# A change to a kernel

A Trainium2 kernel in raw Bass. Each change is traced through the code before it is run; then its result is given, and at the end why.

## The inputs

From the reference program:

~~~python
kernel_name = 'mk_seq_postln_d1_jaxref_r8_24fc2b'
~~~

The reference program's inputs, by name, type and shape:

~~~text
L0_attn_x: float32 [8, 512, 128]
L0_attn_norm_w: float32 [128]
L0_attn_in_proj_w: float32 [512, 128]
L0_attn_conv_w: float32 [256, 1, 4]
L0_attn_conv_b: float32 [256]
L0_attn_x_proj_w: float32 [96, 256]
L0_attn_dt_proj_w: float32 [256, 64]
L0_attn_dt_proj_b: float32 [256]
L0_attn_A_log: float32 [256, 16]
L0_attn_D: float32 [256]
L0_attn_out_proj_w: float32 [128, 256]
L0_ffn_w_gate: int32 [384, 128]
L0_ffn_w_up: int32 [384, 128]
L0_ffn_w_down: int32 [128, 384]
~~~

## The kernel

This version passes the check below. Parts that the changes do not touch are left out, as marked.

~~~python
import concourse.bass as bass
from concourse import mybir
from contextlib import ExitStack
def mamba_swiglu_postln(nc, x, norm_w, in_w, conv_w, conv_b, xp_w, dt_w, dt_b, a_log, d_skip, out_w,
                        gate_w, up_w, down_w, out):
    f32, f32r, i32 = mybir.dt.float32, mybir.dt.float32r, mybir.dt.int32
    ALU, ACT, AX = mybir.AluOpType, mybir.ActivationFunctionType, mybir.AxisListType
    P = 128
    B, T, M = x.shape
    TILES = T // P
    DI = out_w.shape[1]
    HALVES = DI // P
    NS = a_log.shape[1]
    R = dt_w.shape[1]
    TAPS = conv_w.shape[2]
    NL = 4
    DB = P // NL
    BLOCKS = P // DB
    CHUNKS = NS // NL
    QUADS = HALVES * CHUNKS
    GROUPS = BLOCKS * QUADS
    HID = gate_w.shape[0] // P
    XB = R + NS
    XC = XB + NS
    WSCALE = 1.0 / 127.0
    SILU2 = WSCALE * WSCALE * WSCALE / 2
    EPS = 1e-5
    DECAYS = 3
    ctx = ExitStack()
    with ctx:
        def sb(name, shape, dt=f32):
            return ctx.enter_context(nc.sbuf_tensor(name, shape, dt))
        def pair(name, shape, dt=f32):
            return [sb(f"{name}{i}", shape, dt) for i in range(2)]
        def pb(name):
            return ctx.enter_context(nc.psum_tensor(name, [P, T], f32))
        def sem(name):
            return ctx.enter_context(nc.semaphore(name))
        tap_t = sb("tap_t", [M, HALVES, TAPS, P])
        res_t = sb("res_t", [M, HALVES, P])
# ... lines 41 to 47 left out
        nw = sb("nw", [M, 1])
        cw = sb("cw", [P, HALVES, TAPS])
        cb = sb("cb", [P, HALVES])
        dtb = sb("dtb", [P, HALVES])
        dsk = sb("dsk", [P, HALVES])
        a_exp = sb("a_exp", [P, CHUNKS * HALVES * BLOCKS])
        a_neg = sb("a_neg", [P, CHUNKS * HALVES * BLOCKS])
        ident = sb("ident", [P, P])
# ... lines 56 to 63 left out
        h_t = sb("h_t", [M, TAPS - 1 + T])
        z_abs, z_pos, z_e, z_wm, z_ln = [sb(f"z_{n}", [P, HALVES, T]) for n in ("abs", "pos", "e", "wm", "ln")]
        z_w, delta, du = z_abs, z_ln, z_wm
        xd = pair("xd", [XC, T])
        u = pair("u_", [P, HALVES, T])
        sres = pair("sres", [P, HALVES, T])
        delta_rep = sb("delta_rep", [P, HALVES, BLOCKS, T])
        du_rep = sb("du_rep", [P, HALVES, BLOCKS, T])
        b_rep = pair("b_rep", [P, CHUNKS, T])
# ... lines 73 to 86 left out
        in_raw = cut(P, 2 * HALVES * M).rearrange("p (c m) -> p c m", m=M)
        xp_raw, dt_raw = cut(XC, DI), cut(P, HALVES * R).rearrange("p (h r) -> p h r", r=R)
# ... lines 89 to 106 left out
        x1 = sb("x1", [P, TILES, M])
# ... lines 108 to 118 left out
        decay_ps = [pb(f"decay_ps{i}") for i in range(DECAYS)]
        c_ps = pb("c_ps")
        y_ps = pb("y_ps")
# ... lines 122 to 124 left out
        ld_in = sem("ld_in")
        ld_xp = sem("ld_xp")
        ld_cw = sem("ld_cw")
        ld_vec = sem("ld_vec")
        ld_out = sem("ld_out")
        ld_ffn = sem("ld_ffn")
        consts0 = sem("consts0")
        ident_ready = sem("ident_ready")
        consts = sem("consts")
        pad_ready = sem("pad_ready")
        in_scaled = sem("in_scaled")
        wt_turned = sem("wt_turned")
        wt_taken = sem("wt_taken")
        ffn_float = sem("ffn_float")
        al_sorted = sem("al_sorted")
        a_exped = sem("a_exped")
        a_ready = sem("a_ready")
# ... lines 142 to 144 left out
        rs_ready = sem("rs_ready")
# ... lines 146 to 148 left out
        z_step = sem("z_step")
        wm_ready = sem("wm_ready")
        ln_ready = sem("ln_ready")
        soft_step = sem("soft_step")
        delta_ready = sem("delta_ready")
        du_ready = sem("du_ready")
        delta_in = [sem(f"delta_in{h}") for h in range(HALVES)]
        du_in = [sem(f"du_in{h}") for h in range(HALVES)]
        decay_ready = sem("decay_ready")
        prod_ready = sem("prod_ready")
        scanned = sem("scanned")
# ... lines 160 to 179 left out
        PLAN = [["C", "S", "h", "xs0", "proj"],
# ... lines 181 to 184 left out
                ["C", "S", "up2", "b0", "b1"],
                ["C", "S", "down0", "down1", "b2", "b3"],
                ["C", "S"]]
        BANK = {"h": 0, "xs0": 1, "proj": 2, "xs1": 0, "res0": 2, "res1": 1, "xd": 0, "z0": 1, "z1": 2, "x1": 0,
                "gate0": 1, "up0": 2, "gate1": 0, "up1": 1, "gate2": 2, "up2": 0, "b0": 1, "b1": 2,
                "down0": 0, "down1": 1, "b2": 2, "b3": 0}
        ALL_JOBS = [name for quad in PLAN for name in quad if name in BANK]
        OUT_JOBS = [n for n in ALL_JOBS if n in ("proj", "x1") or n[:-1] in ("gate", "up", "down")]
        IN_JOBS = [n for n in ALL_JOBS if n not in OUT_JOBS]
        def jobs_of(k):
            return IN_JOBS if k < 1 else OUT_JOBS if k > B - 2 else ALL_JOBS
        class Iteration:
            def __init__(self, k0, ahead=0):
                self.k0, self.ahead = k0, ahead
                self.scan = 0 <= k0 < B
# ... lines 200 to 205 left out
            def count(self, each, batch, n):
                return each * (self.k0 + batch) + n + each * self.ahead
            def wait(self, eng, s, each, batch, n):
                if each * (self.k0 + batch) + n > 0:
                    eng.wait_ge(s, self.count(each, batch, n))
# ... lines 211 to 214 left out
            def wait_full(self, eng, name):
                eng.wait_ge(full[BANK[name]], self.job_count(name)[1])
            def wait_taken(self, eng, name):
                eng.wait_ge(taken[BANK[name]], self.job_count(name)[1])
# ... lines 219 to 222 left out
            def ps(self, name):
                return dense_ps[BANK[name]]
            def take(self, ins, name):
                ins.then_inc(taken[BANK[name]], 1)
        def run(eng, iteration):
            for k in (-1, 0):
                iteration(Iteration(k))
            with eng.Fori(0, (B - 2) // 2) as i:
                for k in (1, 2):
                    iteration(Iteration(k, 2 * i))
            for k in (B - 1, B):
                iteration(Iteration(k))
        block = ctx.enter_context(nc.Block())
        @block.sync
        def _(sp):
            for s in y_free:
                sp.sem_inc(s, 16)
            xv = x.rearrange("b (i t) m -> t (b i) m", t=P)
            sp.dma_start(x_all[:, 0:TILES, :], xv[:, 0:TILES, :]).then_inc(ld_x0, 16)
            sp.dma_start(xp_raw[:, :], xp_w).then_inc(ld_xp, 16)
            sp.dma_start(dt_raw[:, :, :], dt_w.rearrange("(h d) r -> d h r", h=HALVES)).then_inc(ld_xp, 16)
            sp.dma_start(x_all[:, TILES:, :], xv[:, TILES:, :]).then_inc(ld_x, 16)
            sp.dma_start(gate_raw[:, :, :], gate_w.rearrange("(b h) m -> h b m", h=P)).then_inc(ld_ffn, 16)
            sp.dma_start(up_raw[:, :, :], up_w.rearrange("(b h) m -> h b m", h=P)).then_inc(ld_ffn, 16)
            sp.dma_start(down_raw[:, :], down_w).then_inc(ld_ffn, 16)
            y_rows = out.rearrange("b t m -> (b t) m")
            def replicate(dst, src, h, landed):
                for c in range(BLOCKS):
                    rows = src[c * DB:(c + 1) * DB, h, :].unsqueeze(1).broadcast_to([DB, NL, T])
                    sp.dma_start(dst[:, h, c, :], rows).then_inc(landed[h], 16)
            def iteration(it):
                def value(v):
                    return v if isinstance(v, int) else sp.snap(v)
                if it.ins:
                    halves = [value(it.count(HALVES, 1, h + 1)) for h in range(HALVES)]
                if it.outs:
                    done, row = value(it.count(1, -1, 1)), value((it.k0 - 1 + it.ahead) * T)
                if it.ins:
                    sp.wait_ge(delta_ready, halves[0])
                    replicate(delta_rep, delta, 0, delta_in)
                    sp.wait_ge(du_ready, halves[0])
                    replicate(du_rep, du, 0, du_in)
                    sp.wait_ge(du_ready, halves[1])
                    replicate(delta_rep, delta, 1, delta_in)
                    replicate(du_rep, du, 1, du_in)
                if it.outs:
                    rows = y_rows[row:row + T, :] if isinstance(row, int) else y_rows[bass.ds(row, T), :]
                    sp.wait_ge(y_ready, done)
                    sp.dma_start(rows.rearrange("(i t) m -> t i m", t=P), y_out[it.next][:, :, :]
                                 ).then_inc(y_free[it.next], 16)
            run(sp, iteration)
            for s in y_free:
                sp.wait_ge(s, 16 + 16 * (B // 2))
        @block.tensor
        def _(pe):
            mm, turn = pe.matmul, pe.transpose
            pe.wait_ge(ident_ready, 1)
            pe.wait_ge(ld_in, 16)
            for h in range(HALVES):
                last = turn(decay_ps[2][:, h * P:(h + 1) * P], in_raw[:, HALVES + h, :], ident[:, :])
            last.then_inc(wt_turned, 1)
            pe.wait_ge(in_scaled, 1)
            for h in range(HALVES):
                for j in range(TAPS):
                    last = turn(dense_ps[1 + h][:, j * P:(j + 1) * P], in_tap[:, h, j, :], ident[:, :])
            last.then_inc(wt_turned, 1)
            pe.wait_ge(ld_xp, 32)
            for h in range(HALVES):
                turn(c_ps[:, h * P:h * P + XC], xp_raw[:, h * P:(h + 1) * P], ident[0:XC, 0:XC])
                last = turn(c_ps[0:R, (2 + h) * P:(3 + h) * P], dt_raw[:, h, :], ident[:, :])
            last.then_inc(wt_turned, 1)
            def late_weights():
                pe.wait_ge(ld_out, 32)
                pe.wait_ge(al_sorted, 1)
                e = HALVES * BLOCKS
                for q in range(CHUNKS):
                    turn(y_ps[:, q * e:(q + 1) * e], al_q[:, q, :], ident[0:e, 0:e])
                for h in range(HALVES):
                    last = turn(y_ps[:, (1 + h) * P:(2 + h) * P], out_raw[:, h * P:(h + 1) * P], ident[:, :])
                last.then_inc(wt_turned, 1)
                pe.wait_ge(ffn_float, 3)
                pe.wait_ge(wt_taken, 1)
                for ps, w in zip(decay_ps, (lambda b: gate_f[:, b, :], lambda b: up_f[:, b, :],
                                            lambda b: down_f[:, b * P:(b + 1) * P])):
                    for b in range(HID):
                        last = turn(ps[:, b * P:(b + 1) * P], w(b), ident[:, :])
                    last.then_inc(wt_turned, 1)
# ... lines 310 to 324 left out
            def job(it, name):
                ps, kind, n = it.ps(name), name, 0
                if name != "x1" and name[-1].isdigit():
                    kind, n = name[:-1], int(name[-1])
                it.wait_free(pe, name)
                if kind == "h":
                    it.wait(pe, hx_ready, 1, 1, 1)
                    for i in range(TILES):
                        last = turn(ps[:, i * P:(i + 1) * P], hx[:, i, :], ident[:, :])
                elif kind == "xs":
                    if n == 0:
                        it.wait_taken(pe, "h")
                        if it.k0 == -1:
                            pe.wait_ge(pad_ready, 1)
                    for j in range(TAPS):
                        last = mm(ps[:, :], tap_t[:, n, j, :], h_t[:, j:j + T], start=(j == 0), stop=(j == TAPS - 1))
                elif kind == "res":
                    last = mm(ps[:, :], res_t[:, n, :], h_t[:, TAPS - 1:], start=True, stop=True)
                elif kind == "xd":
                    it.wait_taken(pe, "xs0")
                    it.wait_taken(pe, "xs1")
                    for h in range(HALVES):
                        last = mm(ps[0:XC, :], xb_t[:, h, :], u[it.next][:, h, :],
                                  start=(h == 0), stop=(h == HALVES - 1))
                elif kind == "z":
                    it.wait_taken(pe, "xd")
                    last = mm(ps[:, :], dt_t[:, n, :], xd[it.next][0:R, :], start=True, stop=True)
                elif kind == "b":
                    last = mm(ps[:, :], pick[:, n, :], xd[it.next][:, :], start=True, stop=True)
                elif kind == "proj":
                    it.wait(pe, g_ready, HALVES, -1, HALVES)
                    for i in range(TILES):
                        for h in range(HALVES):
                            last = mm(ps[:, i * P:(i + 1) * P], g[:, h, i * P:(i + 1) * P],
                                      out_t[:, h, :], start=(h == 0), stop=(h == HALVES - 1))
                elif kind == "x1":
                    it.wait(pe, x1_ready, 1, -1, 1)
                    for i in range(TILES):
                        last = turn(ps[:, i * P:(i + 1) * P], x1[:, i, :], ident[:, :])
                elif kind in ("gate", "up"):
                    if name == "gate0":
                        it.wait(pe, x1_hi_ready, 1, -1, 1)
                        it.wait_taken(pe, "x1")
                    w = (gate_t if kind == "gate" else up_t)[:, n, :]
                    mm(ps[:, :], w, x1_hi[:, :], start=True, stop=False)
                    last = mm(ps[:, :], w, x1_lo[:, :], start=False, stop=True)
                elif kind == "down":
                    it.wait_taken(pe, f"up{HID - 1}")
                    for i in range(2):
                        for b in range(HID):
                            last = mm(ps[:, i * P:(i + 1) * P], g_act[:, b, (2 * n + i) * P:(2 * n + i + 1) * P],
                                      down_t[:, b, :], start=(b == 0), stop=(b == HID - 1))
                last.then_inc(full[BANK[name]], 1)
            def iteration(it):
                if it.k0 == -1:
                    pe.wait_ge(wt_taken, 3)
                if it.k0 == 0:
                    pe.wait_ge(skip_ready, 1)
                for quad, names in enumerate(PLAN):
                    for name in names:
                        if name == "C":
                            if it.scan:
                                spread_c(it, quad)
                        elif name == "S":
                            if quad > 0 and it.scan:
                                sum_states(it, quad - 1)
                            if quad == 0 and it.outs:
                                sum_states(it, QUADS - 1, -1)
                        elif name in it.names:
                            if name == "b0" and it.k0 == -1:
                                pe.wait_ge(consts, 1)
                            job(it, name)
                    if it.k0 == -1 and quad == 1:
                        late_weights()
            run(pe, iteration)
        @block.scalar
        def _(act):
            A = act.activation
            act.dma_start(in_raw[:, :, :], in_w.rearrange("(c d) m -> d c m", d=P)).then_inc(ld_in, 16)
            act.dma_start(cw[:, :, :], conv_w.rearrange("(h d) o j -> d h (o j)", h=HALVES)).then_inc(ld_cw, 16)
            act.dma_start(nw[:, :], norm_w.rearrange("(m o) -> m o", o=1)).then_inc(ld_vec, 16)
            with nc.allow_non_contiguous_dma(reason="a few vectors, once"):
                for dst, src in ((cb, conv_b), (dtb, dt_b), (dsk, d_skip)):
                    act.dma_start(dst[:, :], src.rearrange("(h d) -> d h", h=HALVES)).then_inc(ld_vec, 16)
            act.dma_start(al_raw[:, :], a_log.rearrange("(b d) n -> b (d n)", d=DB)).then_inc(ld_out, 16)
            act.dma_start(out_raw[:, :], out_w).then_inc(ld_out, 16)
            act.wait_ge(ld_cw, 16)
            A(a_exp[:, 0:1], cw[:, 0, 0:1], ACT.Silu)
            act.wait_ge(ld_vec, 16 * 4)
            def exp_decay(it, n):
                h, q, c = n // (CHUNKS * BLOCKS), n // BLOCKS % CHUNKS, n % BLOCKS
                if n % (CHUNKS * BLOCKS) == 0:
                    it.wait(act, delta_in[h], 16 * BLOCKS, 0, 16 * BLOCKS)
                last = n - DECAYS if n >= DECAYS else (GROUPS - 1 - n) // DECAYS * DECAYS + n - GROUPS
                it.wait(act, scanned, GROUPS, 0, last + 1)
                col = (q * HALVES + h) * BLOCKS + c
                A(decay_ps[n % DECAYS][:, :], delta_rep[:, h, c, :], ACT.Exp, scale=a_neg[:, col:col + 1]
                  ).then_inc(decay_ready, 1)
            def shift_scale(it, mv, mv_ready, ve, nm, ve_ready):
                it.wait(act, mv_ready, 1, -1, 1)
                A(ve[:, :], mv[:, :, 1], ACT.Copy, bias=EPS)
                A(nm[:, :], mv[:, :, 0], ACT.Copy, scale=-1.0).then_inc(ve_ready, 1)
            def normalise(it, dst, r, rs, nmr, shift_ready, ready):
                it.wait(act, shift_ready, 1, -1, 1)
                for i in range(TILES):
                    last = A(dst[:, i, :], r[:, i, :], ACT.Identity, scale=rs[:, i:i + 1], bias=nmr[:, i:i + 1])
                last.then_inc(ready, 1)
            def scale_x(it):
                for i in range(TILES):
                    at = (it.k0 + 1 + it.ahead) * TILES + i
                    xk = x_all[:, at, :] if isinstance(at, int) else x_all[:, bass.ds(at, 1), :]
                    rk = x_rs[:, at:at + 1] if isinstance(at, int) else x_rs[:, bass.ds(at, 1)]
                    last = A(hx[:, i, :], xk, ACT.Copy, scale=rk)
                last.then_inc(hx_ready, 1)
            def dense(it, step):
                if it.ins:
                    if step == 0:
                        if it.k0 < 1:
                            act.wait_ge(rs_ready, it.k0 + 2)
                        scale_x(it)
                    if step == 2:
                        it.wait_full(act, "h")
                        it.take(A(h_t[:, TAPS - 1:], it.ps("h")[:, :], ACT.Copy, scale=nw[:, 0:1]), "h")
                    if step == 10:
                        it.wait(act, g_ready, HALVES, -1, HALVES)
                        for h in range(HALVES):
                            it.wait_full(act, f"xs{h}")
                            it.take(A(u[it.next][:, h, :], it.ps(f"xs{h}")[:, :], ACT.Silu, bias=cb[:, h:h + 1]),
                                    f"xs{h}")
                        for h in range(HALVES):
                            it.wait_full(act, f"res{h}")
                            it.take(A(sres[it.next][:, h, :], it.ps(f"res{h}")[:, :], ACT.Silu), f"res{h}")
                    if step == 13:
                        it.wait_full(act, "xd")
                        it.take(A(xd[it.next][:, :], it.ps("xd")[0:XC, :], ACT.Copy), "xd")
                    if step in (15, 16):
                        h, name = step - 15, f"z{step - 15}"
                        if h == 0:
                            it.wait(act, delta_ready, HALVES, 0, HALVES)
                        it.wait_full(act, name)
                        A(z_abs[:, h, :], it.ps(name)[:, :], ACT.Abs, bias=dtb[:, h:h + 1]).then_inc(z_step, 1)
                        it.take(A(z_pos[:, h, :], it.ps(name)[:, :], ACT.Relu, bias=dtb[:, h:h + 1]), name)
                    if step == 17:
                        it.wait(act, z_step, 4, 1, 2)
                        A(z_e[:, :, :], z_abs[:, :, :], ACT.Exp, scale=-1.0
                          ).then_inc(z_step, 1 if it.k0 > -1 else 2)
                    if step == 18 and it.k0 > -1:
                        it.wait(act, z_step, 4, 1, 3)
                        A(z_w[:, :, :], z_e[:, :, :], ACT.Copy, bias=1.0).then_inc(z_step, 1)
                    if step == 19 and it.k0 > -1:
                        it.wait(act, du_in[1], 16 * BLOCKS, 0, 16 * BLOCKS)
                        it.wait(act, z_step, 4, 1, 4)
                        A(z_wm[:, :, :], z_w[:, :, :], ACT.Copy, bias=-1.0).then_inc(wm_ready, 1)
                    if step == 22:
                        it.wait(act, z_step, 4, 1, 3)
                        it.wait(act, delta_in[1], 16 * BLOCKS, 0, 16 * BLOCKS)
                        A(z_ln[:, :, :], z_e[:, :, :], ACT.Ln, bias=1.0).then_inc(ln_ready, 1)
                    for q, at in enumerate((23, 24, 27, 28)):
                        if step == at:
                            it.wait_full(act, f"b{q}")
                            it.take(A(b_rep[it.next][:, q, :], it.ps(f"b{q}")[:, :], ACT.Copy), f"b{q}")
                if it.outs:
                    if step == 8:
                        shift_scale(it, mv1, mv1_ready, ve1, nm1, ve1_ready)
# ... lines 489 to 492 left out
                        A(x1_hi[:, :], it.ps("x1")[:, :], ACT.Copy).then_inc(x1_hi_ready, 1)
# ... lines 494 to 500 left out
                    if step == 31:
                        act.wait_ge(y_free[it.next], 16 + 16 * ((it.k0 - 1) // 2) + 8 * it.ahead)
                        normalise(it, y_out[it.next], r2, rs2, nmr2, shift2_ready, y_ready)
            def iteration(it):
                if it.scan:
                    exp_decay(it, 0)
                for n in range(GROUPS):
                    if it.scan and n + 1 < GROUPS:
                        exp_decay(it, n + 1)
                    dense(it, n)
                if it.k0 == -1:
                    act.wait_ge(wt_taken, 4)
                    A(a_exp[:, :], y_ps[:, 0:CHUNKS * HALVES * BLOCKS], ACT.Exp).then_inc(a_exped, 1)
                    act.wait_ge(a_ready, 1)
                    act.wait_ge(wt_taken, 7)
            run(act, iteration)
        @block.gpsimd
        def _(pool):
            TT = pool.tensor_tensor
# ... lines 520 to 536 left out
            def late_setup():
                pool.wait_ge(ld_ffn, 48)
                pool.tensor_copy(gate_f[:], gate_raw[:]).then_inc(ffn_float, 1)
                pool.tensor_copy(up_f[:], up_raw[:]).then_inc(ffn_float, 1)
                pool.tensor_copy(down_f[:], down_raw[:]).then_inc(ffn_float, 1)
                pool.wait_ge(ms_ready, 2)
                TT(x_rs[:, TILES:], x_ms[:, TILES:], powm[:, TILES:], ALU.pow).then_inc(rs_ready, 1)
            def multiply(it, quad):
                h, q = quad // CHUNKS, quad % CHUNKS
                it.wait(pool, scanned, GROUPS, 0, BLOCKS * (quad - 1))
                if q == 0:
                    it.wait(pool, du_in[h], 16 * BLOCKS, 0, 16 * BLOCKS)
                if quad == 0:
                    prev = Iteration(it.k0 - 1, it.ahead)
                    prev.wait_taken(pool, "b2")
                    prev.wait_taken(pool, "b3")
                b = b_rep[it.now][:, q, :].unsqueeze(1).broadcast_to([P, BLOCKS, T])
                TT(prod[quad % 2][:, :, :], du_rep[:, h, :, :], b, ALU.mult).then_inc(prod_ready, 1)
# ... lines 555 to 572 left out
            def iteration(it):
                if it.k0 == -1:
                    late_setup()
                    return
                for quad in range(1, QUADS):
                    if it.scan:
                        if it.k0 == 0 and quad == 1:
                            pool.wait_ge(prod_ready, 1)
                        multiply(it, quad)
                    if it.outs and quad == 2:
                        scale_shift(it, ve1, nm1, ve1_ready, rs1, nmr1, rs1_ready, shift1_ready)
                    if it.ins and quad == 5:
                        error(it, 0)
                        error(it, 1)
                    if it.ins and quad == 6:
                        soften(it, 0)
                        scale_u(it, 0)
                    if it.ins and quad == 7:
                        soften(it, 1)
                if it.outs:
                    scale_shift(it, ve2, nm2, ve2_ready, rs2, nmr2, rs2_ready, shift2_ready)
                if it.ins:
                    multiply(Iteration(it.k0 + 1, it.ahead), 0)
                    scale_u(it, 1)
            run(pool, iteration)
        @block.vector
        def _(dve):
            TT, TS, STT = dve.tensor_tensor, dve.tensor_scalar, dve.scalar_tensor_tensor
# ... lines 601 to 615 left out
                    last = TS(in_tap[:, h, j, :], in_raw[:, h, :], cw[:, h, j:j + 1], None, ALU.mult)
            last.then_inc(in_scaled, 1)
            dve.wait_ge(wt_turned, 1)
            dve.tensor_copy(res_t[:, :, :].rearrange("p c d -> p (c d)"), decay_ps[2][:, 0:HALVES * P]
                            ).then_inc(wt_taken, 1)
            dve.wait_ge(wt_turned, 2)
            for h in range(HALVES):
                last = dve.tensor_copy(tap_t[:, h, :, :].rearrange("p c d -> p (c d)"), dense_ps[1 + h][:, :])
            last.then_inc(wt_taken, 1)
            dve.wait_ge(wt_turned, 3)
            dve.tensor_copy(xb_t[:, :, :], c_ps[:, 0:HALVES * P].rearrange("p (h r) -> p h r", h=HALVES)[:, :, 0:XC])
            dve.tensor_copy(dt_t[:, :, :], c_ps[0:R, HALVES * P:2 * HALVES * P].rearrange(
                "p (h d) -> p h d", h=HALVES)).then_inc(wt_taken, 1)
            def late_setup():
                dve.wait_ge(ld_vec, 16 * 4)
                dve.wait_ge(ident_ready, 1)
                for h in range(HALVES):
                    last = TS(skip_t[:, h, :], ident[:, :], dsk[:, h:h + 1], None, ALU.mult)
# ... lines 634 to 642 left out
                for n, (dst, ps) in enumerate(zip((gate_t, up_t, down_t), decay_ps)):
                    dve.wait_ge(wt_turned, 5 + n)
                    dve.tensor_copy(dst[:, :, :].rearrange("p b h -> p (b h)"), ps[:, 0:HID * P]
                                    ).then_inc(wt_taken, 1)
            def soften_first():
                dve.wait_ge(z_step, 4)
                TS(z_wm[:, :, :], z_e[:, :, :], 1.0, -1.0, ALU.add, ALU.add).then_inc(wm_ready, 1)
                dve.wait_ge(wm_ready, 1)
                TT(z_wm[:, :, :], z_e[:, :, :], z_wm[:, :, :], ALU.subtract).then_inc(soft_step, 2)
                dve.wait_ge(ln_ready, 1)
                for h in range(HALVES):
                    TT(z_ln[:, h, :], z_ln[:, h, :], z_pos[:, h, :], ALU.add).then_inc(soft_step, 1)
                    dve.wait_ge(soft_step, 3 + h)
                    TT(delta[:, h, :], z_ln[:, h, :], z_wm[:, h, :], ALU.add).then_inc(delta_ready, 1)
                    dve.wait_ge(delta_ready, h + 1)
                    TT(du[:, h, :], delta[:, h, :], u[0][:, h, :], ALU.mult).then_inc(du_ready, 1)
                dve.wait_ge(a_exped, 1)
                TS(a_neg[:, :], a_exp[:, :], -1.0, None, ALU.mult).then_inc(a_ready, 1)
            def multiply_first():
                dve.wait_ge(du_in[0], 16 * BLOCKS)
                first = Iteration(-1)
                first.wait_taken(dve, "b0")
                for c in range(BLOCKS):
                    last = TT(prod[0][:, c, :], du_rep[:, 0, c, :], b_rep[0][:, 0, :], ALU.mult)
                last.then_inc(prod_ready, 1)
            def scan(it, n):
                it.wait(dve, weighted_ready, QUADS, 0, n // BLOCKS)
                it.wait(dve, decay_ready, GROUPS, 0, n + 1)
                if n % BLOCKS == 0:
                    it.wait(dve, prod_ready, QUADS, 0, n // BLOCKS + 1)
                dve.tensor_tensor_scan(state[:, n % BLOCKS, :], decay_ps[n % DECAYS][:, :],
                                       prod[n // BLOCKS % 2][:, n % BLOCKS, :], 0.0,
                                       ALU.mult, ALU.add).then_inc(scanned, 1)
# ... lines 676 to 685 left out
            def dense(it, step):
                if it.outs:
                    if step == 2:
                        combine(it, 1, -1)
                    if step == 6:
                        it.wait_full(dve, "proj")
                        lo = (it.k0 - 1 + it.ahead) * TILES
                        xk = x_all[:, lo:lo + TILES, :] if isinstance(lo, int) else x_all[:, bass.ds(lo, TILES), :]
                        it.take(STT(out=r1[:, :, :], in0=xk, scalar=2.0,
                                    in1=it.ps("proj")[:, :].rearrange("p (i m) -> p i m", m=M),
                                    op0=ALU.mult, op1=ALU.add), "proj")
                        it.wait_taken(dve, "proj")
                        for i in range(TILES):
                            last = dve.bn_stats(st1[:, i, :], r1[:, i, :])
                        last.then_inc(ln1_step, 1)
                    if step == 7:
                        for i in range(TILES):
                            last = dve.bn_aggr(mv1[:, i, :], st1[:, i, :])
                        last.then_inc(mv1_ready, 1)
                    if step == 16:
                        it.wait(dve, x1_hi_ready, 1, -1, 1)
                        it.take(TT(x1_lo[:, :], it.ps("x1")[:, :], x1_hi[:, :].bitcast(f32), ALU.subtract), "x1")
                if it.scan and step == 18:
                    combine(it, 0, 0)
                if it.outs:
                    for b, (at, then) in enumerate(((19, 20), (20, 21), (22, 23))):
                        if step == then:
                            it.wait_full(dve, f"up{b}")
                            it.wait_taken(dve, f"gate{b}")
                            it.take(TT(g_act[:, b, :], g_act[:, b, :], it.ps(f"up{b}")[:, :], ALU.mult), f"up{b}")
                    for b, (at, then) in enumerate(((19, 20), (20, 21), (22, 23))):
                        if step == at:
                            it.wait(dve, g_th_ready, HID, -1, b + 1)
                            it.take(STT(out=g_act[:, b, :], in0=g_th[:, b % 2, :], scalar=1.0,
                                        in1=it.ps(f"gate{b}")[:, :], op0=ALU.add, op1=ALU.mult), f"gate{b}")
                    if step in (26, 27):
                        n = step - 26
                        it.wait_full(dve, f"down{n}")
                        it.take(STT(out=r2[:, 2 * n:2 * n + 2, :],
                                    in0=it.ps(f"down{n}")[:, 0:2 * M].rearrange("p (i m) -> p i m", m=M),
                                    scalar=SILU2, in1=x1[:, 2 * n:2 * n + 2, :],
                                    op0=ALU.mult, op1=ALU.add), f"down{n}")
                    if step == 27:
                        for n in range(2):
                            it.wait_taken(dve, f"down{n}")
                        for i in range(TILES):
                            last = dve.bn_stats(st2[:, i, :], r2[:, i, :])
                        last.then_inc(ln2_step, 1)
                    if step == 28:
                        for i in range(TILES):
                            last = dve.bn_aggr(mv2[:, i, :], st2[:, i, :])
                        last.then_inc(mv2_ready, 1)
            def iteration(it):
                if it.k0 == -1:
                    late_setup()
                    soften_first()
                    multiply_first()
                    return
                for n in range(GROUPS):
                    if it.outs and n in (7, 28):
                        it.wait(dve, ln1_step if n == 7 else ln2_step, 1, -1, 1)
                    if it.scan:
                        scan(it, n)
                        if n % BLOCKS == BLOCKS - 1:
                            weigh(it, n // BLOCKS)
                    dense(it, n)
            run(dve, iteration)
_NAMES = ["x", "norm_w", "in_proj_w", "conv_w", "conv_b", "x_proj_w", "dt_proj_w", "dt_proj_b", "A_log", "D",
          "out_proj_w"]
_INS = ["L0_attn_" + n for n in _NAMES] + ["L0_ffn_w_gate", "L0_ffn_w_up", "L0_ffn_w_down"]
def kernel(**inputs):
# ... lines 757 to 761 left out
    for name in _INS:
        a = np.ascontiguousarray(inputs[name])
        arrays[name + "_in"] = a
        args.append(nc.dram_tensor(name + "_in", a.shape, mybir.dt.from_np(a.dtype), kind="ExternalInput").ap())
    shape = np.shape(inputs["L0_attn_x"])
    out = nc.dram_tensor("out_dram", shape, mybir.dt.float32, kind="ExternalOutput").ap()
# ... lines 768 to 771 left out
~~~

## The check

Each version is built for the chip and then run in the instruction-level simulator with its race detector on. The run must end, and the outputs must be finite and agree with the reference within bounds. A version can fail by a data race, a semaphore race, a deadlock, NaN or inf, wrong values, a read of memory that it has not written, or a refusal by the build. The simulator fills memory that was never written with NaN and refuses most reads of bytes that still belong to an earlier tile. The race detector takes semaphore waits and drains, with what follows from them, as order. Queue order serves between TensorE's matmuls and transposes, except in the row-tile case below; on another engine it does not order a compute instruction's write after an earlier compute instruction's read, whatever the distance. It also counts as data races, when nothing orders them, two engines on one PSUM bank and 32-partition quadrant, reads included; two matmuls from different row tiles of one tiling mode into one bank and quadrant; and two Pool instructions in which different Q7 cores both read or both write the same 16 partitions, the cores being counted from each operand's start partition. A wait on an engine's compute instruction covers its earlier compute instructions. Most reads of SBUF or PSUM bytes last written under another tensor's name are refused, padding included.

## Change 1, to the kernel above

~~~diff
--- before.py
+++ after.py
@@ -125,6 +125,7 @@
         ld_in = sem("ld_in")
         ld_xp = sem("ld_xp")
         ld_cw = sem("ld_cw")
+        ld_nw = sem("ld_nw")
         ld_vec = sem("ld_vec")
         ld_out = sem("ld_out")
         ld_ffn = sem("ld_ffn")
@@ -149,11 +150,13 @@
         z_step = sem("z_step")
         wm_ready = sem("wm_ready")
         ln_ready = sem("ln_ready")
+        ln0_ready = sem("ln0_ready")
+        head_step = sem("head_step")
         soft_step = sem("soft_step")
         delta_ready = sem("delta_ready")
         du_ready = sem("du_ready")
-        delta_in = [sem(f"delta_in{h}") for h in range(HALVES)]
-        du_in = [sem(f"du_in{h}") for h in range(HALVES)]
+        delta_in = [[sem(f"delta_in{h}_{c}") for c in range(BLOCKS)] for h in range(HALVES)]
+        du_in = [[sem(f"du_in{h}_{c}") for c in range(BLOCKS)] for h in range(HALVES)]
         decay_ready = sem("decay_ready")
         prod_ready = sem("prod_ready")
         scanned = sem("scanned")
@@ -185,14 +188,15 @@
                 ["C", "S", "up2", "b0", "b1"],
                 ["C", "S", "down0", "down1", "b2", "b3"],
                 ["C", "S"]]
-        BANK = {"h": 0, "xs0": 1, "proj": 2, "xs1": 0, "res0": 2, "res1": 1, "xd": 0, "z0": 1, "z1": 2, "x1": 0,
+        BANK = {"h": 0, "xs0": 1, "proj": 2, "xs1": 0, "res0": 2, "res1": 1, "xd": 0, "z0": 2, "z1": 1, "x1": 0,
                 "gate0": 1, "up0": 2, "gate1": 0, "up1": 1, "gate2": 2, "up2": 0, "b0": 1, "b1": 2,
                 "down0": 0, "down1": 1, "b2": 2, "b3": 0}
         ALL_JOBS = [name for quad in PLAN for name in quad if name in BANK]
         OUT_JOBS = [n for n in ALL_JOBS if n in ("proj", "x1") or n[:-1] in ("gate", "up", "down")]
         IN_JOBS = [n for n in ALL_JOBS if n not in OUT_JOBS]
+        HEAD_JOBS = ["h", "xs0", "xs1", "res0", "xd", "res1", "z0", "z1", "b0", "b1", "b2", "b3"]
         def jobs_of(k):
-            return IN_JOBS if k < 1 else OUT_JOBS if k > B - 2 else ALL_JOBS
+            return HEAD_JOBS if k < 0 else IN_JOBS if k < 1 else OUT_JOBS if k > B - 2 else ALL_JOBS
         class Iteration:
             def __init__(self, k0, ahead=0):
                 self.k0, self.ahead = k0, ahead
@@ -246,10 +250,9 @@
             sp.dma_start(up_raw[:, :, :], up_w.rearrange("(b h) m -> h b m", h=P)).then_inc(ld_ffn, 16)
             sp.dma_start(down_raw[:, :], down_w).then_inc(ld_ffn, 16)
             y_rows = out.rearrange("b t m -> (b t) m")
-            def replicate(dst, src, h, landed):
-                for c in range(BLOCKS):
-                    rows = src[c * DB:(c + 1) * DB, h, :].unsqueeze(1).broadcast_to([DB, NL, T])
-                    sp.dma_start(dst[:, h, c, :], rows).then_inc(landed[h], 16)
+            def replicate(dst, src, h, c, landed):
+                rows = src[c * DB:(c + 1) * DB, h, :].unsqueeze(1).broadcast_to([DB, NL, T])
+                sp.dma_start(dst[:, h, c, :], rows).then_inc(landed[h][c], 16)
             def iteration(it):
                 def value(v):
                     return v if isinstance(v, int) else sp.snap(v)
@@ -259,12 +262,18 @@
                     done, row = value(it.count(1, -1, 1)), value((it.k0 - 1 + it.ahead) * T)
                 if it.ins:
                     sp.wait_ge(delta_ready, halves[0])
-                    replicate(delta_rep, delta, 0, delta_in)
+                    for c in range(BLOCKS if it.k0 > -1 else 1):
+                        replicate(delta_rep, delta, 0, c, delta_in)
                     sp.wait_ge(du_ready, halves[0])
-                    replicate(du_rep, du, 0, du_in)
+                    for c in range(BLOCKS):
+                        if it.k0 == -1 and c > 0:
+                            replicate(delta_rep, delta, 0, c, delta_in)
+                        replicate(du_rep, du, 0, c, du_in)
                     sp.wait_ge(du_ready, halves[1])
-                    replicate(delta_rep, delta, 1, delta_in)
-                    replicate(du_rep, du, 1, du_in)
+                    for c in range(BLOCKS):
+                        replicate(delta_rep, delta, 1, c, delta_in)
+                    for c in range(BLOCKS):
+                        replicate(du_rep, du, 1, c, du_in)
                 if it.outs:
                     rows = y_rows[row:row + T, :] if isinstance(row, int) else y_rows[bass.ds(row, T), :]
                     sp.wait_ge(y_ready, done)
@@ -277,20 +286,20 @@
         def _(pe):
             mm, turn = pe.matmul, pe.transpose
             pe.wait_ge(ident_ready, 1)
-            pe.wait_ge(ld_in, 16)
-            for h in range(HALVES):
-                last = turn(decay_ps[2][:, h * P:(h + 1) * P], in_raw[:, HALVES + h, :], ident[:, :])
-            last.then_inc(wt_turned, 1)
             pe.wait_ge(in_scaled, 1)
             for h in range(HALVES):
                 for j in range(TAPS):
                     last = turn(dense_ps[1 + h][:, j * P:(j + 1) * P], in_tap[:, h, j, :], ident[:, :])
             last.then_inc(wt_turned, 1)
-            pe.wait_ge(ld_xp, 32)
-            for h in range(HALVES):
-                turn(c_ps[:, h * P:h * P + XC], xp_raw[:, h * P:(h + 1) * P], ident[0:XC, 0:XC])
-                last = turn(c_ps[0:R, (2 + h) * P:(3 + h) * P], dt_raw[:, h, :], ident[:, :])
-            last.then_inc(wt_turned, 1)
+            def early_weights():
+                for h in range(HALVES):
+                    last = turn(decay_ps[2][:, h * P:(h + 1) * P], in_raw[:, HALVES + h, :], ident[:, :])
+                last.then_inc(wt_turned, 1)
+                pe.wait_ge(ld_xp, 32)
+                for h in range(HALVES):
+                    turn(c_ps[:, h * P:h * P + XC], xp_raw[:, h * P:(h + 1) * P], ident[0:XC, 0:XC])
+                    last = turn(c_ps[0:R, (2 + h) * P:(3 + h) * P], dt_raw[:, h, :], ident[:, :])
+                last.then_inc(wt_turned, 1)
             def late_weights():
                 pe.wait_ge(ld_out, 32)
                 pe.wait_ge(al_sorted, 1)
@@ -301,7 +310,7 @@
                     last = turn(y_ps[:, (1 + h) * P:(2 + h) * P], out_raw[:, h * P:(h + 1) * P], ident[:, :])
                 last.then_inc(wt_turned, 1)
                 pe.wait_ge(ffn_float, 3)
-                pe.wait_ge(wt_taken, 1)
+                pe.wait_ge(wt_taken, 2)
                 for ps, w in zip(decay_ps, (lambda b: gate_f[:, b, :], lambda b: up_f[:, b, :],
                                             lambda b: down_f[:, b * P:(b + 1) * P])):
                     for b in range(HID):
@@ -377,7 +386,17 @@
                 last.then_inc(full[BANK[name]], 1)
             def iteration(it):
                 if it.k0 == -1:
-                    pe.wait_ge(wt_taken, 3)
+                    for name in it.names:
+                        if name == "xs0":
+                            early_weights()
+                            pe.wait_ge(wt_taken, 1)
+                        if name == "res0":
+                            pe.wait_ge(wt_taken, 3)
+                        if name == "b0":
+                            late_weights()
+                            pe.wait_ge(consts, 1)
+                        job(it, name)
+                    return
                 if it.k0 == 0:
                     pe.wait_ge(skip_ready, 1)
                 for quad, names in enumerate(PLAN):
@@ -391,18 +410,14 @@
                             if quad == 0 and it.outs:
                                 sum_states(it, QUADS - 1, -1)
                         elif name in it.names:
-                            if name == "b0" and it.k0 == -1:
-                                pe.wait_ge(consts, 1)
                             job(it, name)
-                    if it.k0 == -1 and quad == 1:
-                        late_weights()
             run(pe, iteration)
         @block.scalar
         def _(act):
             A = act.activation
             act.dma_start(in_raw[:, :, :], in_w.rearrange("(c d) m -> d c m", d=P)).then_inc(ld_in, 16)
             act.dma_start(cw[:, :, :], conv_w.rearrange("(h d) o j -> d h (o j)", h=HALVES)).then_inc(ld_cw, 16)
-            act.dma_start(nw[:, :], norm_w.rearrange("(m o) -> m o", o=1)).then_inc(ld_vec, 16)
+            act.dma_start(nw[:, :], norm_w.rearrange("(m o) -> m o", o=1)).then_inc(ld_nw, 16)
             with nc.allow_non_contiguous_dma(reason="a few vectors, once"):
                 for dst, src in ((cb, conv_b), (dtb, dt_b), (dsk, d_skip)):
                     act.dma_start(dst[:, :], src.rearrange("(h d) -> d h", h=HALVES)).then_inc(ld_vec, 16)
@@ -410,11 +425,10 @@
             act.dma_start(out_raw[:, :], out_w).then_inc(ld_out, 16)
             act.wait_ge(ld_cw, 16)
             A(a_exp[:, 0:1], cw[:, 0, 0:1], ACT.Silu)
-            act.wait_ge(ld_vec, 16 * 4)
             def exp_decay(it, n):
                 h, q, c = n // (CHUNKS * BLOCKS), n // BLOCKS % CHUNKS, n % BLOCKS
-                if n % (CHUNKS * BLOCKS) == 0:
-                    it.wait(act, delta_in[h], 16 * BLOCKS, 0, 16 * BLOCKS)
+                if q == 0:
+                    it.wait(act, delta_in[h][c], 16, 0, 16)
                 last = n - DECAYS if n >= DECAYS else (GROUPS - 1 - n) // DECAYS * DECAYS + n - GROUPS
                 it.wait(act, scanned, GROUPS, 0, last + 1)
                 col = (q * HALVES + h) * BLOCKS + c
@@ -436,53 +450,56 @@
                     rk = x_rs[:, at:at + 1] if isinstance(at, int) else x_rs[:, bass.ds(at, 1)]
                     last = A(hx[:, i, :], xk, ACT.Copy, scale=rk)
                 last.then_inc(hx_ready, 1)
+            def silu(it, name, dst, h):
+                it.wait_full(act, f"{name}{h}")
+                it.take(A(dst[it.next][:, h, :], it.ps(f"{name}{h}")[:, :], ACT.Silu,
+                          bias=cb[:, h:h + 1] if name == "xs" else 0.0), f"{name}{h}")
+            def z_parts(it, h):
+                name = f"z{h}"
+                it.wait_full(act, name)
+                A(z_abs[:, h, :], it.ps(name)[:, :], ACT.Abs, bias=dtb[:, h:h + 1]).then_inc(z_step, 1)
+                it.take(A(z_pos[:, h, :], it.ps(name)[:, :], ACT.Relu, bias=dtb[:, h:h + 1]), name)
+            def take_b(it, q):
+                it.wait_full(act, f"b{q}")
+                it.take(A(b_rep[it.next][:, q, :], it.ps(f"b{q}")[:, :], ACT.Copy), f"b{q}")
             def dense(it, step):
                 if it.ins:
                     if step == 0:
-                        if it.k0 < 1:
-                            act.wait_ge(rs_ready, it.k0 + 2)
+                        if it.k0 == 0:
+                            act.wait_ge(rs_ready, 2)
                         scale_x(it)
                     if step == 2:
                         it.wait_full(act, "h")
                         it.take(A(h_t[:, TAPS - 1:], it.ps("h")[:, :], ACT.Copy, scale=nw[:, 0:1]), "h")
                     if step == 10:
                         it.wait(act, g_ready, HALVES, -1, HALVES)
-                        for h in range(HALVES):
-                            it.wait_full(act, f"xs{h}")
-                            it.take(A(u[it.next][:, h, :], it.ps(f"xs{h}")[:, :], ACT.Silu, bias=cb[:, h:h + 1]),
-                                    f"xs{h}")
-                        for h in range(HALVES):
-                            it.wait_full(act, f"res{h}")
-                            it.take(A(sres[it.next][:, h, :], it.ps(f"res{h}")[:, :], ACT.Silu), f"res{h}")
+                        for name, dst in (("xs", u), ("res", sres)):
+                            for h in range(HALVES):
+                                silu(it, name, dst, h)
                     if step == 13:
                         it.wait_full(act, "xd")
                         it.take(A(xd[it.next][:, :], it.ps("xd")[0:XC, :], ACT.Copy), "xd")
                     if step in (15, 16):
-                        h, name = step - 15, f"z{step - 15}"
-                        if h == 0:
+                        if step == 15:
                             it.wait(act, delta_ready, HALVES, 0, HALVES)
-                        it.wait_full(act, name)
-                        A(z_abs[:, h, :], it.ps(name)[:, :], ACT.Abs, bias=dtb[:, h:h + 1]).then_inc(z_step, 1)
-                        it.take(A(z_pos[:, h, :], it.ps(name)[:, :], ACT.Relu, bias=dtb[:, h:h + 1]), name)
+                        z_parts(it, step - 15)
                     if step == 17:
                         it.wait(act, z_step, 4, 1, 2)
                         A(z_e[:, :, :], z_abs[:, :, :], ACT.Exp, scale=-1.0
-                          ).then_inc(z_step, 1 if it.k0 > -1 else 2)
-                    if step == 18 and it.k0 > -1:
+                          ).then_inc(z_step, 1)
+                    if step == 18:
                         it.wait(act, z_step, 4, 1, 3)
                         A(z_w[:, :, :], z_e[:, :, :], ACT.Copy, bias=1.0).then_inc(z_step, 1)
-                    if step == 19 and it.k0 > -1:
-                        it.wait(act, du_in[1], 16 * BLOCKS, 0, 16 * BLOCKS)
+                    if step == 19:
+                        it.wait(act, prod_ready, QUADS, 0, CHUNKS + 1)
                         it.wait(act, z_step, 4, 1, 4)
                         A(z_wm[:, :, :], z_w[:, :, :], ACT.Copy, bias=-1.0).then_inc(wm_ready, 1)
                     if step == 22:
                         it.wait(act, z_step, 4, 1, 3)
-                        it.wait(act, delta_in[1], 16 * BLOCKS, 0, 16 * BLOCKS)
                         A(z_ln[:, :, :], z_e[:, :, :], ACT.Ln, bias=1.0).then_inc(ln_ready, 1)
                     for q, at in enumerate((23, 24, 27, 28)):
                         if step == at:
-                            it.wait_full(act, f"b{q}")
-                            it.take(A(b_rep[it.next][:, q, :], it.ps(f"b{q}")[:, :], ACT.Copy), f"b{q}")
+                            take_b(it, q)
                 if it.outs:
                     if step == 8:
                         shift_scale(it, mv1, mv1_ready, ve1, nm1, ve1_ready)
@@ -501,18 +518,41 @@
                     if step == 31:
                         act.wait_ge(y_free[it.next], 16 + 16 * ((it.k0 - 1) // 2) + 8 * it.ahead)
                         normalise(it, y_out[it.next], r2, rs2, nmr2, shift2_ready, y_ready)
+            def head(it):
+                act.wait_ge(rs_ready, 1)
+                scale_x(it)
+                act.wait_ge(ld_nw, 16)
+                it.wait_full(act, "h")
+                it.take(A(h_t[:, TAPS - 1:], it.ps("h")[:, :], ACT.Copy, scale=nw[:, 0:1]), "h")
+                act.wait_ge(ld_vec, 16 * 3)
+                silu(it, "xs", u, 0)
+                silu(it, "xs", u, 1)
+                silu(it, "res", sres, 0)
+                it.wait_full(act, "xd")
+                it.take(A(xd[it.next][:, :], it.ps("xd")[0:XC, :], ACT.Copy), "xd")
+                silu(it, "res", sres, 1)
+                for h in range(HALVES):
+                    z_parts(it, h)
+                    act.wait_ge(z_step, 2 * h + 1)
+                    A(z_e[:, h, :], z_abs[:, h, :], ACT.Exp, scale=-1.0).then_inc(z_step, 1)
+                    act.wait_ge(z_step, 2 * h + 2)
+                    A(z_ln[:, h, :], z_e[:, h, :], ACT.Ln, bias=1.0).then_inc((ln0_ready, ln_ready)[h], 1)
+                act.wait_ge(wt_taken, 4)
+                A(a_exp[:, :], y_ps[:, 0:CHUNKS * HALVES * BLOCKS], ACT.Exp).then_inc(a_exped, 1)
+                for q in range(CHUNKS):
+                    take_b(it, q)
+                act.wait_ge(a_ready, 1)
+                act.wait_ge(wt_taken, 7)
             def iteration(it):
+                if it.k0 == -1:
+                    head(it)
+                    return
                 if it.scan:
                     exp_decay(it, 0)
                 for n in range(GROUPS):
                     if it.scan and n + 1 < GROUPS:
                         exp_decay(it, n + 1)
                     dense(it, n)
-                if it.k0 == -1:
-                    act.wait_ge(wt_taken, 4)
-                    A(a_exp[:, :], y_ps[:, 0:CHUNKS * HALVES * BLOCKS], ACT.Exp).then_inc(a_exped, 1)
-                    act.wait_ge(a_ready, 1)
-                    act.wait_ge(wt_taken, 7)
             run(act, iteration)
         @block.gpsimd
         def _(pool):
@@ -545,7 +585,8 @@
                 h, q = quad // CHUNKS, quad % CHUNKS
                 it.wait(pool, scanned, GROUPS, 0, BLOCKS * (quad - 1))
                 if q == 0:
-                    it.wait(pool, du_in[h], 16 * BLOCKS, 0, 16 * BLOCKS)
+                    for c in range(BLOCKS):
+                        it.wait(pool, du_in[h][c], 16, 0, 16)
                 if quad == 0:
                     prev = Iteration(it.k0 - 1, it.ahead)
                     prev.wait_taken(pool, "b2")
@@ -578,6 +619,8 @@
                     if it.scan:
                         if it.k0 == 0 and quad == 1:
                             pool.wait_ge(prod_ready, 1)
+                        if it.k0 == 0 and quad < CHUNKS:
+                            Iteration(-1).wait_taken(pool, f"b{quad}")
                         multiply(it, quad)
                     if it.outs and quad == 2:
                         scale_shift(it, ve1, nm1, ve1_ready, rs1, nmr1, rs1_ready, shift1_ready)
@@ -616,18 +659,18 @@
                     last = TS(in_tap[:, h, j, :], in_raw[:, h, :], cw[:, h, j:j + 1], None, ALU.mult)
             last.then_inc(in_scaled, 1)
             dve.wait_ge(wt_turned, 1)
-            dve.tensor_copy(res_t[:, :, :].rearrange("p c d -> p (c d)"), decay_ps[2][:, 0:HALVES * P]
-                            ).then_inc(wt_taken, 1)
-            dve.wait_ge(wt_turned, 2)
             for h in range(HALVES):
                 last = dve.tensor_copy(tap_t[:, h, :, :].rearrange("p c d -> p (c d)"), dense_ps[1 + h][:, :])
             last.then_inc(wt_taken, 1)
+            dve.wait_ge(wt_turned, 2)
+            dve.tensor_copy(res_t[:, :, :].rearrange("p c d -> p (c d)"), decay_ps[2][:, 0:HALVES * P]
+                            ).then_inc(wt_taken, 1)
             dve.wait_ge(wt_turned, 3)
             dve.tensor_copy(xb_t[:, :, :], c_ps[:, 0:HALVES * P].rearrange("p (h r) -> p h r", h=HALVES)[:, :, 0:XC])
             dve.tensor_copy(dt_t[:, :, :], c_ps[0:R, HALVES * P:2 * HALVES * P].rearrange(
                 "p (h d) -> p h d", h=HALVES)).then_inc(wt_taken, 1)
             def late_setup():
-                dve.wait_ge(ld_vec, 16 * 4)
+                dve.wait_ge(ld_vec, 16 * 3)
                 dve.wait_ge(ident_ready, 1)
                 for h in range(HALVES):
                     last = TS(skip_t[:, h, :], ident[:, :], dsk[:, h:h + 1], None, ALU.mult)
@@ -645,24 +688,24 @@
                     dve.tensor_copy(dst[:, :, :].rearrange("p b h -> p (b h)"), ps[:, 0:HID * P]
                                     ).then_inc(wt_taken, 1)
             def soften_first():
-                dve.wait_ge(z_step, 4)
-                TS(z_wm[:, :, :], z_e[:, :, :], 1.0, -1.0, ALU.add, ALU.add).then_inc(wm_ready, 1)
-                dve.wait_ge(wm_ready, 1)
-                TT(z_wm[:, :, :], z_e[:, :, :], z_wm[:, :, :], ALU.subtract).then_inc(soft_step, 2)
-                dve.wait_ge(ln_ready, 1)
                 for h in range(HALVES):
+                    dve.wait_ge(z_step, 2 * h + 2)
+                    TS(z_wm[:, h, :], z_e[:, h, :], 1.0, -1.0, ALU.add, ALU.add).then_inc((head_step, wm_ready)[h], 1)
+                    dve.wait_ge((head_step, wm_ready)[h], 1)
+                    TT(z_wm[:, h, :], z_e[:, h, :], z_wm[:, h, :], ALU.subtract).then_inc(soft_step, 1)
+                    dve.wait_ge((ln0_ready, ln_ready)[h], 1)
                     TT(z_ln[:, h, :], z_ln[:, h, :], z_pos[:, h, :], ALU.add).then_inc(soft_step, 1)
-                    dve.wait_ge(soft_step, 3 + h)
+                    dve.wait_ge(soft_step, 2 * h + 2)
                     TT(delta[:, h, :], z_ln[:, h, :], z_wm[:, h, :], ALU.add).then_inc(delta_ready, 1)
                     dve.wait_ge(delta_ready, h + 1)
                     TT(du[:, h, :], delta[:, h, :], u[0][:, h, :], ALU.mult).then_inc(du_ready, 1)
                 dve.wait_ge(a_exped, 1)
                 TS(a_neg[:, :], a_exp[:, :], -1.0, None, ALU.mult).then_inc(a_ready, 1)
             def multiply_first():
-                dve.wait_ge(du_in[0], 16 * BLOCKS)
                 first = Iteration(-1)
                 first.wait_taken(dve, "b0")
                 for c in range(BLOCKS):
+                    dve.wait_ge(du_in[0][c], 16)
                     last = TT(prod[0][:, c, :], du_rep[:, 0, c, :], b_rep[0][:, 0, :], ALU.mult)
                 last.then_inc(prod_ready, 1)
             def scan(it, n):
~~~

### Trace

1. Hunks in order.
- New semaphores `ld_nw`, `ln0_ready`, `head_step`. `delta_in` and `du_in` become one semaphore per half and block.
- `BANK`: z0 moves to 2, z1 to 1. `HEAD_JOBS` serves k < 0.
- SP: `replicate` takes one block c. In the head the delta and du copies interleave.
- PE: the tap turn comes first; `early_weights` (res, then xp/dt) runs before xs0; `late_weights` runs before b0 and waits `wt_taken` 2; the head is a flat loop.
- ACT: `nw` loads on `ld_nw`; `exp_decay` waits per block; the step 19 and 22 waits change; `head` replaces the k0 == -1 path.
- Pool: waits per block, plus waits for b1 to b3 at k0 == 0.
- DVE: tap copy before res copy, `ld_vec` 48, `soften_first` per half, `multiply_first` per block.

2. Do the bank counts survive? HEAD order per bank is: bank 0 h, xs1, xd, b3; bank 1 xs0, res1, z1, b0; bank 2 res0, z0, b1, b2. That is four per bank. IN_JOBS has the same members and, as far as the BANK listing shows, the same order within each bank. `job_count`, `wait_free` and PLAN rows 1 to 4 are left out; equal members give equal totals to later iterations.

3. Steady state with z swapped: bank 2 runs proj, res0, z0, up0; bank 1 runs xs0, res1, z1, gate0. ACT takes res at step 10, z0 at 15, z1 at 16. Could gate0, now behind z1, block ACT? `exp_decay(it, 17)` before step 16 needs scan 14, which needs weighing of quads 0 to 2 only. Taking z1 depends on nothing that gate0 produces. No cycle appears.

4. Weight setup. `wt_turned` is 1 for taps, 2 for res, 3 for xp/dt, and DVE waits in that order. `wt_taken` is 1 tap, 2 res, 3 xb/dt. xs0 writes dense bank 1 after `wt_taken` 1. res0 writes bank 2 after 3, by when `res_t`, `xb_t` and `dt_t` exist. Job h writes bank 0 while DVE reads banks 1 and 2, so there is no bank conflict. `late_weights` overwrites `decay_ps[2]` after `wt_taken` 2, the res copy, and that number matches the new order.

5. PE no longer waits on `ld_in`, yet reads `in_raw`. `in_scaled` 1 comes from DVE's TS over `in_raw`, which came in one DMA. DVE's own wait lies in the left-out lines; given that wait, the order follows through `in_scaled`. `xp_raw` keeps `ld_xp` 32.

6. Could h before early_weights form a cycle? h needs `hx_ready` 1, from `scale_x`, from `rs_ready` 1. Its source, through `ms_ready`, is in left-out lines. If the first mean square came after DVE's `wt_turned` 3 wait, this would hang. The printed Pool code waits `ms_ready` 2 only for `x_rs[:, TILES:]`, and the first `TILES` tiles of x have their own load `ld_x0`, so nothing printed puts the first one late. This is residual uncertainty, with no fault shown.

7. Vectors: `ld_vec` now totals 3*16 = 48. ACT waits 48 before using `cb`; DVE waits 48 before `dsk`. `nw` is read after `ld_nw` 16. Later ACT uses follow in the program. No printed wait for 64 remains.

8. ACT head against PE head: takes run h, xs0, xs1, res0, xd, res1, z0, z1, then b0 to b3, in PE's order. xd on PE needs xs0 and xs1 taken. ACT reaches `wt_taken` 4 after z1; PE reaches `late_weights` after z1. DVE takes 4 there, then 5 to 7. DVE's `soften_first` follows and needs only ACT items already issued. ACT issues `a_exped` and b0 to b3 before waiting on `a_ready`, so DVE passes `a_exped`. Its b0 wait is met by `take_b`. No cycle.

9. Head semaphore totals. `z_step`: z_abs0 1, z_e0 2, z_abs1 3, z_e1 4. Waits 1, 2, 3, 4 on ACT and 2, 4 on DVE match; the next iteration waits 4*1+2 = 6. `soft_step`: two per half, waits 2 and 4, total 4 as before (2+1+1). `wm_ready` and `ln_ready` total 1 each; the half-0 events go to `head_step` and `ln0_ready`. `delta_ready` and `du_ready` total 2.

10. Head data. `z_pos` h precedes `z_e` h on ACT, so `z_step` 2h+2 covers it. The in-place `z_wm` subtract waits for its TS. `delta` aliases `z_ln` and `du` aliases `z_wm`; the du write waits `delta_ready` h+1, closing the read of `z_wm`. Half 1 work touches other bytes than the DMAs reading half 0. At k0 = 0 step 17, ACT overwrites `z_e`, read earlier by its own Ln. Order runs ln0_ready/ln_ready to DVE, `delta_ready` 2, then ACT step 15.

11. SP head: delta block 0 after `delta_ready` 1, the rest after `du_ready` 1, half 1 after `du_ready` 2. Each block's semaphore gains 16 per iteration. `exp_decay` waits 16*k0+16 at q == 0 for n = 0..3 and 16..19, and later q reuse those blocks in ACT's program order. With one semaphore per transfer, no other copy can fill its count; the Trainium skill's "DMA: Bandwidth & Descriptors" names shared counts as the hazard.

12. Step 22 lost its `delta_in[1]` wait before writing `z_ln`, which the DMAs read. ACT has by then issued `exp_decay` 23, so waits for n = 16..19 on `delta_in[1][0..3]`, and n = 0..3 for half 0, have passed. This closes.

13. Step 19 replaces `du_in[1]` by `prod_ready` 8*k0+5 before writing `z_wm`. The fifth product is quad 4, h = 1, q = 0, before which Pool waits all four `du_in[1][c]`. Half 0 at k0 = 0: DVE waited each `du_in[0][c]`, gave `prod_ready` 1, and Pool waits for it; later trips use Pool's quad 0. Hang? `exp_decay(it, 20)` already needs scan 17, which needs that product, so none. Pool's read of `delta` in the previous `scale_u` is ordered through `du_ready`, the DMA and this chain.

14. b_rep: formerly `a_exped` came after all takes and carried b1 to b3 to Pool. Now `a_exped` precedes them. Does Pool read b1 unordered? `Iteration(-1).wait_taken(pool, f"b{quad}")` for quads 1 to 3 supplies it; b0 is reached via `prod_ready` 1, behind DVE's b0 wait. Quads 4 to 7 reuse the same rows.

15. PSUM and first decay: ACT reads `y_ps` after `wt_taken` 4 while PE turns into `decay_ps`, other banks. ACT's first `exp_decay` follows `wt_taken` 7 and `a_ready`. `hx` and `h_t` rewrites at k0 = 0 follow full waits on h and res1 in the head. Padding of `h_t` keeps `pad_ready` in job xs0.

16. Operands are slices of forms already used; Silu gets bias 0.0 for res. Fifteen more semaphores are small against the 256 on the core, of which some are reserved.

17. Forecast: no fault follows from the printed lines. The riskiest new access is ACT's `z_wm` write at step 19 over bytes DMAs read, closed by the `prod_ready` wait of `CHUNKS + 1` behind Pool's `du_in[h][c]` waits. What remains is the hidden start of the statistics and the `cut` layout. A pass is expected.

Verdict before the run: it passes the check (chance of passing: 86 in 100).

### Result

The version passed the check.

## Why change 1 passed

A near version failed with a data race:

~~~text
RaceCondition: Single-core race (core 0)
READ(b_rep0) without proper synchronization with prior op WRITE(b_rep0) which is Activation instruction #30, but this READ is only synchronized with Activation instructions through #29.
Prior Instruction I-969 : ACT Activation wait:S[full2]>=3 out=[dt.float32@b_rep0_set+512:[[2048, 128], [1, 512]]] in=[dt.float32@dense_ps2_set:[[512, 128], [1, 512]], 0, 1, 0] func=ActivationFunctionType.Copy  update:S[taken2]++1
[cut]
~~~

From that version to this one:

~~~diff
--- before.py
+++ after.py
@@ -620,4 +620,6 @@
                         if it.k0 == 0 and quad == 1:
                             pool.wait_ge(prod_ready, 1)
+                        if it.k0 == 0 and quad < CHUNKS:
+                            Iteration(-1).wait_taken(pool, f"b{quad}")
                         multiply(it, quad)
                     if it.outs and quad == 2:
~~~

The easiest place to break is `b_rep[0]`. In the old start, ACT issued `a_exped` after all four `b` takes, so DVE's `dve.wait_ge(a_exped, 1)`, followed by `prod_ready`, carried those writes to Pool. In `head`, `a_exped` comes before `take_b`. DVE then waits only for `b0` in `multiply_first`, so Pool's `prod_ready` wait covers ACT only through that take. `Iteration(-1).wait_taken(pool, f"b{quad}")` restores the order for quad 1. For quads 2 and 3 it is redundant: their `scanned` waits (4 and 8) need scans, whose decays ACT issues after all four takes, while the count for quad 1 at k0 = 0 is 0 and gives no wait.

The near version lacks exactly this wait. Its message names the write `b_rep0_set+512` with `S[full2]>=3` and `update:S[taken2]++1`. Rows are 512 long, so this is q = 1. Bank 2 in the head runs `res0`, `z0`, `b1`, so its third job is `b1`. Counting ACT's 8 DMAs and then its activations, `b0` is #29 and `b1` is #30. "Only synchronized with Activation instructions through #29" therefore fits an order that stops at `b0`. The printed message does not name the reader. The added lines touch only Pool at k0 = 0, quads 1 to 3, and of these only the `multiply` of quad 1 reads row 1, so that is the reader. The rule, that a read needs a wait covering the write on another engine, comes from the check and the message.

On a chip. No chip run of this version is shown, and a pass in the simulator leaves that open.

The trace in hindsight. The forecast was right. Step 14 decided it: it names the lost `a_exped` path, `b0` reaching Pool through `prod_ready` 1, and the added waits for quads 1 to 3. The recount holds: `z_step` 4 and `soft_step` 4 in the head, `prod_ready` 8*k0+5, `ld_vec` 48, 15 added semaphores. The message's `full2` value 3 for `b1` confirms step 2's bank 2 order. Step 17 ranks the `z_wm` write as riskiest, while the near run broke at the place of step 14. Steps 2, 3, 5, 6 and 13 lean partly on left-out lines (PLAN rows, `job_count`, `wait_free`, DVE's load wait, the start of the statistics, the body of `scale_u`); the pass settles their open doubts for the simulator.

To carry over. When a start-up path moves a semaphore increment ahead of writes on the same engine, list every consumer on other engines that relied on that increment for those writes. Check that each now has a wait covering the last write it reads, not just the first one.
